# A change to a kernel

A Trainium2 kernel in raw Bass. Each change is traced through the code before it is run; then its result is given, and at the end why.

## The inputs

From the reference program:

~~~python
kernel_name = 'mk_sandwich_d1_jaxref_r8_51b853'
_drawn_inputs = setup_inputs
def setup_inputs(seed: int=0):
    np.random.seed(seed)
    _w = jnp.asarray
    def _L0_attn_setup():
        import jax, jax.numpy as jnp
        import numpy as np
        import math
        D_MODEL = 128
        NUM_HEADS = 16
        D_HEAD = D_MODEL // NUM_HEADS
        BATCH = 4
        SEQ = 256
        def _trunc_normal(key, shape, sd):
            return sd * jax.random.truncated_normal(key, -3.0, 3.0, shape, dtype=jnp.float32)
        key = jax.random.key(seed)
        kx, kq, kk, kv, ko = jax.random.split(key, 5)
        sd = (2.0 / (NUM_HEADS * D_HEAD + D_MODEL)) ** 0.5
        x = jax.random.normal(kx, (BATCH, SEQ, D_MODEL), dtype=jnp.float32)
        WQ = _trunc_normal(kq, (NUM_HEADS, D_HEAD, D_MODEL), sd)
        WK = _trunc_normal(kk, (NUM_HEADS, D_HEAD, D_MODEL), sd)
        WV = _trunc_normal(kv, (NUM_HEADS, D_HEAD, D_MODEL), sd)
        WO = _trunc_normal(ko, (NUM_HEADS, D_MODEL, D_HEAD), sd)
        return {'x': x, 'WQ': WQ, 'WK': WK, 'WV': WV, 'WO': WO}
    _L0_attn_in = _L0_attn_setup()
    def _L0_ffn_setup():
        import jax, jax.numpy as jnp
        import numpy as np
        E, D, F = (8, 128, 512)
        B, S = (4, 256)
        def _layernorm(x, g, b, eps=1e-05):
            mu = jnp.mean(x, axis=-1, keepdims=True)
            var = jnp.var(x, axis=-1, keepdims=True)
            return (x - mu) * jax.lax.rsqrt(var + eps) * g + b
        key = jax.random.key(seed)
        ks = jax.random.split(key, 5)
        return {'input_features': jax.random.normal(ks[0], (B, S, D), jnp.float32), 'centroids': jax.random.normal(ks[1], (E, D), jnp.float32) * 0.1, 'ln_g': jnp.ones((E, D), jnp.float32), 'ln_b': jnp.zeros((E, D), jnp.float32), 'w1': jax.random.normal(ks[2], (E, F, D), jnp.float32) * (1.0 / np.sqrt(D).astype(np.float32)), 'b1': jnp.zeros((E, F), jnp.float32), 'w2': jax.random.normal(ks[3], (E, D, F), jnp.float32) * (1.0 / np.sqrt(F).astype(np.float32)), 'b2': jnp.zeros((E, D), jnp.float32)}
    _L0_ffn_in = _L0_ffn_setup()
    _d = {'L0_attn_x': _L0_attn_in['x'], 'L0_attn_WQ': _L0_attn_in['WQ'], 'L0_attn_WK': _L0_attn_in['WK'], 'L0_attn_WV': _L0_attn_in['WV'], 'L0_attn_WO': _L0_attn_in['WO'], 'L0_ffn_centroids': _L0_ffn_in['centroids'], 'L0_ffn_ln_g': _L0_ffn_in['ln_g'], 'L0_ffn_ln_b': _L0_ffn_in['ln_b'], 'L0_ffn_w1': _L0_ffn_in['w1'], 'L0_ffn_b1': _L0_ffn_in['b1'], 'L0_ffn_w2': _L0_ffn_in['w2'], 'L0_ffn_b2': _L0_ffn_in['b2']}
    _x0 = _d['L0_attn_x']
    _d['L0_attn_x'] = jax.random.normal(jax.random.fold_in(jax.random.key(seed), 1), (16, 256, 128), dtype=_x0.dtype)
    del _x0
    return _d
def setup_inputs(seed=0):
    import zlib
    import numpy as np
    out = dict(_drawn_inputs(seed))
    spreads = {'L0_ffn_ln_g': (1.0, 0.2),
     'L0_ffn_ln_b': (0.0, 0.368),
     'L0_ffn_b1': (0.0, 0.375),
     'L0_ffn_b2': (0.0, 0.271)}
    factors = {}
    for name, (base, spread) in spreads.items():
        noise = np.random.default_rng([zlib.crc32(name.encode()), seed]).standard_normal(out[name].shape)
        drawn = base * np.exp(spread * noise) if base else spread * noise
        out[name] = jnp.asarray(drawn.astype(out[name].dtype))
    for name, factor in factors.items():
        out[name] = (out[name] * factor).astype(out[name].dtype)
    return out
~~~

## The kernel

This version passes the check below. Parts that the changes do not touch are left out, as marked.

~~~python
from contextlib import ExitStack
import numpy as np
import concourse.bass as bass
from concourse import mybir
ALU = mybir.AluOpType
ACT = mybir.ActivationFunctionType
AX_X = mybir.AxisListType.X
F32 = mybir.dt.float32
BF16 = mybir.dt.bfloat16
I32 = mybir.dt.int32
U32 = mybir.dt.uint32
P = 128
EPS = 1e-5
NEG = -1e30
class Nth:
    def __init__(self, k, trip=None, unroll=1):
        self.k, self.trip, self.unroll = k, trip, unroll
    def plus(self, n):
        return Nth(self.k + n, self.trip, self.unroll)
    def times(self, a, b=0):
        return a * self.k + b if self.trip is None else self.trip * (self.unroll * a) + (a * self.k + b)
    def turns(self, ring, a, b=0):
        here = a * (self.k // ring) + b
        return here if self.trip is None else self.trip * (self.unroll // ring * a) + here
    def slot(self, ring):
        assert self.trip is None or self.unroll % ring == 0
        return self.k % ring
    def follows(self, n):
        return self.k >= n
    def pick(self, table, width=1, step=1, b=0):
        at = self.times(step, b)
        if self.trip is None:
            return table[:, at:at + width]
        return table[:, bass.ds(at, width)]
def sandwich_kernel(nc, x, attn_w, w1t, w2t, ln_cols, b1_cols, b2, cent_t, out):
    B, SEQ, D = x.shape
    NH = 16
    DH = D // NH
    E, _, F = w1t.shape
    NT = B * SEQ // P
    FC = F // P
    NG = NH // 4
    SCALE = float(DH) ** -0.5
    ST = NT + E
    ROW = D + 1
    SP1 = F + 2 + FC
    assert D == P and SEQ == 2 * P and B % 2 == 0
    RING = 3
    UB, UT = 3, 4
# ... lines 50 to 52 left out
    z_dram = nc.dram_tensor("z_rows", (NT * P + ST * P, D), F32, kind="Internal").ap()
    qk_dram = nc.dram_tensor("qk_parts", (RING, 2, 3, DH, NH, SEQ), BF16, kind="Internal").ap()
    sh_dram = nc.dram_tensor("shift_rows", (RING, 2, 2, 8 * SEQ), BF16, kind="Internal").ap()
    with ExitStack() as ctx:
# ... lines 57 to 62 left out
        wat = sb("wat", [P, 4, D])
        w1_tab = sb("w1_tab", [P, E, SP1])
        w2_tab = sb("w2_tab", [P, E * FC * D])
        b2_tab = sb("b2_tab", [P, E * D])
        cent = sb("cent", [P, E])
# ... lines 68 to 70 left out
        before = sb("before", [P, P], BF16)
        onesb = sb("onesb", [P, P], BF16)
        mhalf = sb("mhalf", [P, NT])
        x_all = sb("x_all", [P, NT, D])
        late = sb("late", [P, NT * (D + ROW)])
        f_all = late[:, 0:NT * D].rearrange("p (t d) -> p t d", d=D)
        pay = late[:, NT * D:].rearrange("p (t d) -> p t d", d=ROW)
        fill = late[:, 0:ST * ROW].rearrange("p (t d) -> p t d", d=ROW)
        mvx = sb("mvx", [P, NT, 2])
        vex = sb("vex", [P, NT])
        rsx = sb("rsx", [P, NT])
        stx = sb("stx", [P, NT, 6])
        xn = sb("xn", [P, RING, 2, D])
# ... lines 84 to 99 left out
        yb = sb("yb", [P, RING, 2, D])
        yn = sb("yn", [P, 2, D])
        fb = sb("fb", [P, 2, D])
# ... lines 103 to 107 left out
        aff = sb("aff", [P, NT, E])
# ... lines 109 to 112 left out
        down = sb("down", [P, E])
        steps = sb("steps", [P, NT])
        slots = sb("slots", [P, ST])
        ntile = sb("ntile", [P, 4, E])
        tstart = sb("tstart", [P, E])
# ... lines 118 to 123 left out
        def carve(table, *shapes):
            flat = table[:].rearrange("p a b c d -> p (a b c d)" if len(table.shape) == 5 else
                                      "p a b c -> p (a b c)" if len(table.shape) == 4 else "p a b -> p (a b)")
            at, views = 0, []
            for shape in shapes:
                n = int(np.prod(shape))
                view = flat[:, at:at + n]
# ... lines 131 to 135 left out
                at += n
            return views
        hot, base, cnt, above, over = carve(p0, (NT, E), (NT, E), (2, NT, E), (E, NT), (ST, E))
        (hot_words,) = carve(p1, (NT * E // 2,))
        hotb = hot_words.bitcast(BF16).rearrange("p (t e) -> p t e", e=E)
        xs, w1s, nT, hs = carve(vaug, (4, ROW), (2, SP1), (2, P), (2, FC, P))
        (zo,) = carve(oT, (4, D))
        ids = sb("ids", [P, 4], I32)
        z_all = aug[:, 0:2 * NT * D].bitcast(F32).rearrange("p (t d) -> p t d", d=D)
        mvz = sb("mvz", [P, NT, 2])
        stz = sb("stz", [P, NT, 6])
        vez = sb("vez", [P, NT])
        rsz = sb("rsz", [P, NT])
        nbz = sb("nbz", [P, NT])
        S = ps("S", [P, 2, 512])
        ST0 = ps("ST0", [P, 4, SEQ])
# ... lines 152 to 158 stand in the diff
                 "ln_st ln_ag ln_ve ln_rs yn_d x2_d f_d fc_d pay_d fT_r fT_d aff_r aff_d id_in "
                 "ex_d hot_d cnt_r rt pos_d scat w1_d id_d xsT_r nT_d h_r ha_d hd_d z_r zo_d "
                 "zf_d st_z agg_z ve_z rs_z nb_z zn_d out_w tl").split()
        s = {n: sem(n) for n in names}
        qk_w = [sem(f"qk_w{p}") for p in range(RING)]
# ... lines 164 to 171 left out
        LAST = B - 1
        def part(p, c):
            return qkp[:, p, c:6 - c:5 - 2 * c, :]
        def hidden(p, c):
            return S[:, p, c * P:(c + 1) * P] if c < FC // 2 else ST0[:, 2 * p:2 * p + 2].rearrange("p a n -> p (a n)")[
                :, (c - FC // 2) * P:(c - FC // 2 + 1) * P]
        def wait_fixed(eng, name, value):
            if not isinstance(value, int):
                value = eng.compute_val(value)
            eng.wait_ge(s["consts"], 1)
            eng.wait_ge(name, value)
        def iterations(eng, step):
            first = UB + 1
            trips = (B - 3 - first) // UB
            for i in range(first):
                step(Nth(i))
            with eng.Fori(0, trips) as trip:
                for k in range(UB):
                    step(Nth(first + k, trip, UB))
            for i in range(first + trips * UB, B + 3):
                step(Nth(i))
        def tiles(eng, step):
            for k in range(-2, UT):
                step(Nth(k))
            with eng.Fori(0, ST // UT - 2) as trip:
                for k in range(UT):
                    step(Nth(UT + k, trip, UT))
            for k in range(ST - UT, ST):
                step(Nth(k))
        def at(i, stage):
            b = i.plus(stage)
            return b if 0 <= b.k <= LAST else None
# ... lines 204 to 212 stand in the diff
                if b.follows(RING):
                    wait_fixed(sp, aug_in[p], b.turns(RING, 96))
                sp.dma_start(qk_dram[p].rearrange("s c d h t -> (d h) (s c) t"), qkp[:, p]).then_inc(qk_w[p], 16)
            def parts_in(b):
                p = b.slot(RING)
                wait_fixed(sp, qk_w[p], b.turns(RING, 16, 16))
                if b.follows(RING):
                    wait_fixed(sp, s["st1_r"], b.times(NG, -NG * (RING - 1)))
                row = 0
                for n in (3, 2, 1):
                    rows = n * DH
                    sp.dma_start(qaug[row:row + rows, p], qk_dram[p, 0, 0:n].rearrange("c d h t -> (c d) h t"))\
                        .then_inc(aug_in[p], 16)
                    sp.dma_start(kaug[row:row + rows, p], qk_dram[p, 1, 3 - n:3].rearrange("c d h t -> (c d) h t"))\
                        .then_inc(aug_in[p], 16)
                    row += rows
            def shift(b, half):
                p = b.slot(RING)
                wait_fixed(sp, s["sh_d"], b.times(2, half + 1))
                if b.follows(RING):
                    wait_fixed(sp, sh_in[half], b.times(16, -16 * (RING - 1)))
                sp.dma_start(sh_dram[p, half].rearrange("c (r t) -> (c r) t", t=P), nmT[:, p, half])\
                    .then_inc(sh_w[half], 16)
                wait_fixed(sp, sh_w[half], b.times(16, 16))
                if b.follows(RING):
                    wait_fixed(sp, s["st1_r"], b.times(NG, -NG * (RING - 1)))
                sp.dma_start(qaug[SHIFT:P, p, 8 * half:8 * half + 8],
                             sh_dram[p, half].rearrange("c (h t) -> c h t", t=SEQ)).then_inc(sh_in[half], 16)
            parts_out(Nth(0))
            sp.wait_ge(s["qzero"], 1)
            sp.wait_ge(s["kone"], 1)
            parts_in(Nth(0))
            parts_out(Nth(1))
            sp.wait_ge(s["qzero"], 3)
            sp.wait_ge(s["kone"], 3)
# ... lines 248 to 267 stand in the diff
                        .then_inc(s["w_ffn"], 16)
                if i.k == 1:
                    sp.wait_ge(s["ids_r"], 3)
                    sp.dma_start(xs_dram.rearrange("(t p) d -> p t d", p=P), fill[:, :, :]).then_inc(s["zero_w"], 16)
            iterations(sp, step)
            sp.wait_ge(s["scat"], 16 * NT)
            def rows_in(t):
                p = t.slot(4)
                if t.follows(4):
                    wait_fixed(sp, s["id_d"], t.times(1, -3))
                    wait_fixed(sp, s["xsT_r"], t.times(1, -3))
                if t.trip is None:
# ... lines 280 to 282 left out
                sp.dma_start(xs[:, p], src).then_inc(xs_in[p], 16)
            for t in range(UT):
                rows_in(Nth(t))
            with sp.Fori(0, ST // UT - 1) as trip:
                for k in range(UT):
                    rows_in(Nth(UT + k, trip, UT))
            for p in range(4):
                sp.wait_ge(z_sc[p], 4 * ST)
            for c in range(NT // 4):
                sp.dma_start(z_all[:, 4 * c:4 * c + 4, :],
                             z_dram[4 * c * P:4 * (c + 1) * P, :].rearrange("(t p) d -> p t d", p=P)).then_inc(z_in[c], 16)
            ov = out.rearrange("b (t p) d -> p (b t) d", p=P)
            for c in range(NT // 4):
                sp.wait_ge(s["out_w"], c + 1)
                sp.dma_start(ov[:, 4 * c:4 * c + 4, :], x_all[:, 4 * c:4 * c + 4, :]).then_inc(out_s, 16)
            sp.wait_ge(out_s, 16 * (NT // 4))
        @block.gpsimd
        def _(pool):
            g = nc.gpsimd
            two_ones = float(np.array([0x3F803F80], np.uint32).view(np.float32)[0])
            g.memset(ident[:, :], 0.0).then_inc(s["pmem"], 1)
            g.memset(mhalf[:, :], -0.5).then_inc(s["consts"], 1)
            pool.wait_ge(s["pmem"], 1)
            g.affine_select(out=ident[:, :], in_=ident[:, :], compare_op=ALU.not_equal, fill=1.0, base=0,
# ... lines 307 to 313 stand in the diff
            g.memset(onesb[:, :], 1.0).then_inc(s["consts"], 1)
            g.tensor_copy(identb[:, :], ident[:, :]).then_inc(s["consts"], 1)
            pool.wait_ge(s["pmem"], 3)
            g.affine_select(out=causal[:, :, :], in_=causal[:, :, :], compare_op=ALU.is_ge, fill=NEG, base=0,
                            pattern=[[0, 4], [-1, P]], channel_multiplier=1).then_inc(s["consts"], 1)
            g.affine_select(out=before[:, :], in_=before[:, :], compare_op=ALU.is_gt, fill=0.0, base=0,
                            pattern=[[1, P]], channel_multiplier=-1).then_inc(s["consts"], 1)
            def low(b):
                p = b.slot(RING)
                pool.wait_ge(s["mid_d"], b.times(1, 1))
                if b.follows(RING):
                    pool.wait_ge(qk_w[p], b.turns(RING, 16))
                g.tensor_tensor(part(p, 2), res1[:, :, :], part(p, 1), op=ALU.subtract).then_inc(s["parts_d"], 1)
# ... lines 327 to 335 left out
            def power(b, n):
                pool.wait_ge(s["ln_ve"], b.times(3, n + 1))
                g.tensor_tensor(rs_ln[:, n], ve_ln[:, n], mhalf[:, 0:2], op=ALU.pow).then_inc(s["ln_rs"], 1)
            low(Nth(0))
            g.memset(kaug[:, 1].bitcast(F32), two_ones).then_inc(s["kone"], 1)
# ... lines 341 to 347 stand in the diff
                   allow_small_or_imprecise_dtypes=True).then_inc(s["consts"], 1)
            g.iota(steps[:, :], [[P, NT]], base=0, channel_multiplier=0,
                   allow_small_or_imprecise_dtypes=True).then_inc(s["consts"], 1)
            g.iota(slots[:, :], [[1, ST]], base=0, channel_multiplier=0,
                   allow_small_or_imprecise_dtypes=True).then_inc(s["consts"], 1)
# ... lines 353 to 358 stand in the diff
                    select(t, 0)
                if t:
# ... lines 361 to 368 stand in the diff
                    power(ln, 1)
                if t:
# ... lines 371 to 376 stand in the diff
                    g.tensor_copy(pay[:, :, D:ROW].bitcast(I32).rearrange("p t o -> p (t o)"), tokid[:, :])\
                        .then_inc(s["id_in"], 1)
            iterations(pool, step)
            pool.wait_ge(s["pay_d"], B)
# ... lines 381 to 390 left out
            for t in range(UT):
                rows_out(Nth(t))
            with pool.Fori(0, ST // UT - 1) as trip:
                for k in range(UT):
                    rows_out(Nth(UT + k, trip, UT))
            for c in range(NT // 4):
                q = slice(4 * c, 4 * c + 4)
                pool.wait_ge(s["ve_z"], c + 1)
                g.tensor_tensor(rsz[:, q], vez[:, q], mhalf[:, 0:4], op=ALU.pow).then_inc(s["rs_z"], 1)
                if c >= 1:
                    q = slice(4 * c - 4, 4 * c)
                    pool.wait_ge(s["zn_d"], c)
                    g.tensor_tensor(x_all[:, q], x_all[:, q], f_all[:, q], op=ALU.add).then_inc(s["out_w"], 1)
            q = slice(NT - 4, NT)
            pool.wait_ge(s["zn_d"], NT // 4)
            g.tensor_tensor(x_all[:, q], x_all[:, q], f_all[:, q], op=ALU.add).then_inc(s["out_w"], 1)
        @block.scalar
        def _(act):
            a = nc.scalar
            def xnT_out(b):
                p = b.slot(RING)
                act.wait_ge(s["xnT_r"], b.times(1, 1))
                if b.follows(RING):
                    act.wait_ge(s["v_r"], b.times(1, 1 - RING))
                a.activation(xnT[:, p], M[:, 0:SEQ], ACT.Copy).then_inc(s["xnT_d"], 1)
            def high(b):
                p = b.slot(RING)
                act.wait_ge(s["qk_r"], b.times(1, 1))
                if b.follows(RING):
                    act.wait_ge(qk_w[p], b.turns(RING, 16))
                a.activation(part(p, 0), M[:, :].rearrange("p (s t) -> p s t", s=2), ACT.Copy).then_inc(s["hi_d"], 1)
            def middle(b):
                p = b.slot(RING)
                act.wait_ge(s["r1_d"], b.times(1, 1))
                a.activation(part(p, 1), res1[:, :, :], ACT.Copy).then_inc(s["mid_d"], 1)
            def shift_out(b, half):
                act.wait_ge(s["shT_r"], b.times(2, half + 1))
                if b.follows(RING):
                    act.wait_ge(sh_w[half], b.times(16, 16 * (1 - RING)))
                a.activation(nmT[:, b.slot(RING), half], M[:, 0:P // 2].bitcast(BF16)[0:32, 0:P], ACT.Copy).then_inc(s["sh_d"], 1)
            def v_out(b):
# ... lines 432 to 435 left out
                else:
                    act.wait_ge(s["vones"], p + 1)
                a.activation(vaug[:, p, :, :, 0:DH], M[:, 0:SEQ].rearrange("p (t h d) -> p t h d", t=2, d=DH),
                             ACT.Copy).then_inc(s["v_d"], 1)
            def exp_near(i, gr):
                act.wait_ge(s["st0_r"], i.times(NG, gr + 1))
                if i.k > 0 or gr >= 2:
                    act.wait_ge(s["pv"], i.times(NG, gr - 1))
                a.activation(p0[:, gr % 2], ST0[:, :, :], ACT.Exp, scale=SCALE).then_inc(s["exp0"], 1)
            def exp_far(i, gr):
                act.wait_ge(s["st1_r"], i.times(NG, gr + 1))
                a.activation(p1[:, gr % 2], ST1[:, :, :], ACT.Exp, scale=SCALE).then_inc(s["exp1"], 1)
            def o_out(i, half):
                act.wait_ge(s["pv"], i.times(NG, 2 * half + 2))
                if i.follows(1):
                    act.wait_ge(s["otr_r"], i.times(2))
                a.activation(oT[:, 2 * half:2 * half + 2], O[:, half], ACT.Copy).then_inc(s["o_ev"], 1)
# ... lines 453 to 462 left out
            def f_copy(i):
                act.wait_ge(s["f_d"], i.times(1, 1))
                if i.k == 0:
                    act.wait_ge(s["zero_w"], 16)
                a.activation(i.pick(f_all, 2, 2), fb[:, :, :], ACT.Copy).then_inc(s["fc_d"], 1)
            def fT_out(i):
                act.wait_ge(s["fT_r"], i.times(1, 1))
                if i.follows(1):
                    act.wait_ge(s["aff_r"], i.times(1))
                a.activation(fT[:, :, :], M[:, 0:SEQ].rearrange("p (t n) -> p t n", t=2), ACT.Copy).then_inc(s["fT_d"], 1)
            def aff_out(i):
                act.wait_ge(s["aff_r"], i.times(1, 1))
                a.activation(i.pick(aff, 2, 2), M[:, 0:2 * E].rearrange("p (t e) -> p t e", e=E), ACT.Copy).then_inc(s["aff_d"], 1)
            for n in (0, 1):
                xnT_out(Nth(n))
                high(Nth(n))
# ... lines 479 to 517 stand in the diff
                    onT_out(old)
                if t:
# ... lines 520 to 525 stand in the diff
            def enter(t):
                p = t.slot(2)
                act.wait_ge(s["w1_d"], t.times(1, 1))
                act.wait_ge(s["xsT_r"], t.times(1, 1))
                if t.follows(2):
                    act.wait_ge(s["h_r"], t.times(2, -2))
                a.activation(nT[:, p], (M, ST1[:, 0])[p][:, 0:P], ACT.Identity, scale=w1s[:, p, F:F + 1],
                             bias=w1s[:, p, F + 1:F + 2]).then_inc(s["nT_d"], 1)
            def relu(t):
# ... lines 535 to 538 left out
                for c in range(FC // 2):
                    last = a.activation(hs[:, p, c], hidden(p, c), ACT.Relu, bias=w1s[:, p, F + 2 + c:F + 3 + c])
# ... lines 541 to 553 left out
        def _(pe):
            mm = nc.tensor.matmul
            m_free = [[]]
            def take_m():
                for name, value in m_free[0]:
                    pe.wait_ge(s[name], value)
            def transpose_x(b):
                take_m()
                pe.wait_ge(s["xn_r"], b.times(1, 1))
                for t in (0, 1):
                    last = nc.tensor.transpose(M[:, t * P:(t + 1) * P], xn[:, b.slot(RING), t], ident[:, :])
                last.then_inc(s["xnT_r"], 1)
                m_free[0] = [("xnT_d", b.times(1, 1))]
            def project_qk(b):
                take_m()
                pe.wait_ge(s["xnT_d"], b.times(1, 1))
                for w in (0, 1):
                    last = mm(M[:, w * SEQ:(w + 1) * SEQ], wat[:, w], xnT[:, b.slot(RING)], start=True, stop=True)
                last.then_inc(s["qk_r"], 1)
                m_free[0] = [("hi_d", b.times(1, 1)), ("r1_d", b.times(1, 1))]
            def project_v(b):
# ... lines 575 to 579 left out
                m_free[0] = [("v_d", b.times(1, 1))]
            def transpose_shift(b, half):
                take_m()
                pe.wait_ge(s["nm_d"], b.times(2, half + 1))
                nc.tensor.transpose(M[:, 0:P // 2].bitcast(BF16)[0:32, 0:P],
                                    nmp[:, b.slot(RING), half].rearrange("p c r -> p (c r)"), identb[:, :]).then_inc(s["shT_r"], 1)
                m_free[0] = [("sh_d", b.times(2, half + 1))]
            def scores_by_query(b, gr, u):
                p = b.slot(RING)
                n = 3 * gr + u
                if n == 0:
                    pe.wait_ge(aug_in[p], b.turns(RING, 96, 96))
                if b.k > 0 or n >= 2:
                    pe.wait_ge(s["red"], b.times(12, n - 1))
                bank = S[:, n % 2]
                q, k = qaug[0:SHIFT, p], kaug[0:SHIFT, p]
                if u == 0:
                    mm(bank, identb[:, :], causal[:, :, :], start=True, stop=False)
                    for j in range(4):
                        h = 4 * gr + j
                        last = mm(bank[:, j * P:(j + 1) * P], q[:, h, 0:P], k[:, h, 0:P], start=False, stop=(j == 3))
                else:
                    mm(bank.rearrange("p (j c n) -> p j c n", j=2, c=2)[:, :, 1], identb[:, :], causal[:, 0:2],
                       start=True, stop=False)
                    for j in range(2):
                        h = 4 * gr + 2 * (u - 1) + j
                        for kb in (0, 1):
                            last = mm(bank[:, j * SEQ + kb * P:j * SEQ + (kb + 1) * P], q[:, h, P:SEQ],
                                      k[:, h, kb * P:(kb + 1) * P], start=False, stop=(j == 1 and kb == 1))
                last.then_inc(s["s_r"], 1)
# ... lines 610 to 642 left out
            def transpose_o(i, qb):
# ... lines 644 to 648 left out
                m_free[0] = [("on_d", i.times(2, qb + 1))]
            def transpose_on(i):
# ... lines 651 to 655 left out
                m_free[0] = [("onT_d", i.times(1, 1))]
            def project_o(i):
                take_m()
                for qb in (0, 1):
                    last = mm(M[:, qb * P:(qb + 1) * P], onT[:, qb * P:(qb + 1) * P], wat[:, 3], start=True, stop=True)
                last.then_inc(s["y_r"], 1)
                m_free[0] = [("y_d", i.times(1, 1))]
            def transpose_f(i):
                take_m()
                pe.wait_ge(s["f_d"], i.times(1, 1))
                for t in (0, 1):
                    last = nc.tensor.transpose(M[:, t * P:(t + 1) * P], fb[:, t], ident[:, :])
                last.then_inc(s["fT_r"], 1)
                m_free[0] = [("fT_d", i.times(1, 1))]
            def affinities(i):
# ... lines 671 to 677 stand in the diff
                m_free[0] = [("aff_d", i.times(1, 1))]
            pe.wait_ge(s["consts"], 2)
            pe.wait_ge(s["w_attn"], 16)
            for n in (0, 1):
                transpose_x(Nth(n))
# ... lines 683 to 705 stand in the diff
                        transpose_shift(nxt, 0)
                    if gr == 3 and old:
                        transpose_on(old)
                    if t:
# ... lines 710 to 735 stand in the diff
            mm(M[:, 0:NT * E], before[:, :], hb, start=True, stop=True)
            mm(M[:, NT * E:2 * NT * E], onesb[:, :], hb, start=True, stop=True).then_inc(s["cnt_r"], 1)
            pe.wait_ge(s["rt"], 1)
            def enter(t):
                p = t.slot(2)
# ... lines 741 to 743 left out
                nc.tensor.transpose((M, ST1[:, 0])[p][:, 0:P], xs[:, t.slot(4), 0:D], ident[:, :]).then_inc(s["xsT_r"], 1)
            def up(t):
                p = t.slot(2)
                pe.wait_ge(s["nT_d"], t.times(1, 1))
                for c in range(FC):
# ... lines 749 to 753 left out
            def down_(t):
                p = t.slot(2)
                if t.trip is None:
                    e = pe.value_load(eidx[0:1, t.k:t.k + 1], min_val=0, max_val=E - 1)
                else:
                    e = pe.value_load(eidx[0:1, bass.ds(t.times(1), 1)], min_val=0, max_val=E - 1)
# ... lines 760 to 762 left out
                for c in range(FC):
                    if c == FC // 2:
                        pe.wait_ge(s["hd_d"], t.times(1, 1))
                    last = mm(O[:, p, 0, 0:D], hs[:, p, c], w2_tab[:, bass.ds(e * (FC * D) + c * D, D)],
                              start=(c == 0), stop=(c == FC - 1))
# ... lines 768 to 777 left out
        def _(dve):
            v = nc.vector
            def x_stats(lo, hi, n):
                for t in range(lo, hi):
                    last = v.bn_stats(stx[:, t], x_all[:, t])
                last.then_inc(s["st_x"], 1)
                dve.wait_ge(s["st_x"], n)
                for t in range(lo, hi):
                    last = v.bn_aggr(mvx[:, t], stx[:, t])
                last.then_inc(s["agg_x"], 1)
                dve.wait_ge(s["agg_x"], n)
# ... lines 789 to 795 stand in the diff
            def normalise_x(b):
                p = b.slot(RING)
                if b.follows(RING):
                    dve.wait_ge(s["xnT_r"], b.times(1, 1 - RING))
                for t in (0, 1):
                    src = b.pick(x_all, 1, 2, t).rearrange("p o d -> p (o d)")
                    last = v.tensor_scalar(xn[:, p, t], src, b.pick(mvx, 1, 2, t)[:, :, 0], b.pick(rsx, 1, 2, t),
                                           ALU.subtract, ALU.mult)
                last.then_inc(s["xn_r"], 1)
            def residue(b):
                dve.wait_ge(s["hi_d"], b.times(1, 1))
                if b.follows(1):
                    dve.wait_ge(s["parts_d"], b.times(1))
                v.tensor_tensor(res1[:, :, :], M[:, :].rearrange("p (s t) -> p s t", s=2), part(b.slot(RING), 0),
                                ALU.subtract).then_inc(s["r1_d"], 1)
# ... lines 811 to 838 left out
            def ln_src(b, n):
                if n == 0:
                    return lambda t: yb[:, b.slot(RING), t]
                if n == 1:
                    return lambda t: b.pick(x_all, 1, 2, t).rearrange("p o d -> p (o d)")
# ... lines 844 to 866 left out
            def add_y(b):
                dve.wait_ge(s["yn_d"], b.times(1, 1))
                xb = b.pick(x_all, 2, 2)
                v.tensor_tensor(xb, xb, yn[:, :, :], ALU.add).then_inc(s["x2_d"], 1)
            dve.wait_ge(s["rs_x"], 1)
            normalise_x(Nth(0))
            normalise_x(Nth(1))
            v.memset(qaug[:, 1].bitcast(F32), 0.0).then_inc(s["qzero"], 1)
# ... lines 875 to 882 stand in the diff
            v.memset(vaug[:, 1, :, :, DH:DH + 1], 1.0).then_inc(s["vones"], 1)
            v.memset(vaug[:, 2, :, :, DH:DH + 1], 1.0).then_inc(s["vones"], 1)
            for gr in range(NG):
                for u in range(3):
# ... lines 887 to 895 stand in the diff
                    maxima(nxt, 0, 0)
                if l3:
                    if l3.k == 0:
                        dve.wait_ge(s["zero_w"], 16)
                    ln_apply(l3, 2, lambda t: l3.pick(pay, 1, 2, t).rearrange("p o d -> p (o d)")[:, 0:D], "pay_d")
                if l2:
                    ln_stats(l2, 0)
                if nxt:
                    maxima(nxt, 0, 1)
                if l2:
                    ln_aggregate(l2, 0)
                if nxt:
# ... lines 908 to 915 stand in the diff
                    divide(old, 0)
                if nxt:
                    maxima(nxt, 1, 1)
                if l2:
                    if l2.follows(1):
                        dve.wait_ge(s["x2_d"], l2.times(1))
                    ln_apply(l2, 0, lambda t: yn[:, t], "yn_d")
                if old:
                    divide(old, 1)
# ... lines 925 to 927 left out
                if l2:
                    add_y(l2)
                if nxt:
                    maxima(nxt, 2, 0)
                if l2:
                    ln_stats(l2, 1)
                if nxt:
                    maxima(nxt, 2, 1)
                if l2:
                    ln_aggregate(l2, 1)
                if nxt:
                    maxima(nxt, 2, 2)
                if l2:
                    ln_variance(l2, 1)
# ... lines 942 to 944 left out
                if l2:
                    if l2.follows(1):
                        dve.wait_ge(s["fT_r"], l2.times(1))
                        dve.wait_ge(s["fc_d"], l2.times(1))
                    ln_apply(l2, 1, lambda t: fb[:, t], "f_d")
                    ln_stats(l2, 2)
                if nxt:
                    maxima(nxt, 3, 2)
                if l2:
                    ln_aggregate(l2, 2)
                if nxt:
# ... lines 956 to 961 stand in the diff
                chain[0] += 1
                ins.then_inc(s["tl"], 1)
                dve.wait_ge(s["tl"], chain[0])
            dve.wait_ge(s["aff_d"], B)
            dve.wait_ge(s["consts"], 9)
            link(v.tensor_reduce(amax[:, :], aff[:, :, :], op=ALU.max, axis=AX_X))
            by_t = amax[:, :].unsqueeze(2).to_broadcast([P, NT, E])
            link(v.tensor_tensor(hot[:, :, :], aff[:, :, :], by_t, ALU.is_equal))
            link(v.tensor_tensor(hot[:, :, :], hot[:, :, :], down[:, :].unsqueeze(1).to_broadcast([P, NT, E]), ALU.mult))
            link(v.tensor_reduce(key[:, :], hot[:, :, :], op=ALU.max, axis=AX_X))
            link(v.tensor_tensor(hot[:, :, :], hot[:, :, :], key[:, :].unsqueeze(2).to_broadcast([P, NT, E]), ALU.is_equal))
            v.tensor_copy(hotb[:, :, :], hot[:, :, :]).then_inc(s["hot_d"], 1)
            dve.wait_ge(s["cnt_r"], 1)
            v.tensor_copy(base[:, :, :], M[:, 0:NT * E].rearrange("p (t e) -> p t e", e=E))
            link(v.tensor_copy(cnt[:, 0], M[:, NT * E:2 * NT * E].rearrange("p (t e) -> p t e", e=E)))
# ... lines 977 to 983 left out
            link(v.tensor_tensor(above[:, :, :], cnt[:, cur, NT - 1].unsqueeze(2).to_broadcast([P, E, NT]),
                                 steps[:, :].unsqueeze(1).to_broadcast([P, E, NT]), ALU.is_gt))
            link(v.tensor_reduce(ntile[:, 0], above[:, :, :], op=ALU.add, axis=AX_X))
            tcur, n = 0, 1
            while n < E:
                v.tensor_copy(ntile[:, tcur + 1, 0:n], ntile[:, tcur, 0:n])
                link(v.tensor_tensor(ntile[:, tcur + 1, n:E], ntile[:, tcur, n:E], ntile[:, tcur, 0:E - n], ALU.add))
# ... lines 991 to 993 left out
            link(v.tensor_tensor(base[:, :, :], base[:, :, :], tstart[:, :].unsqueeze(1).to_broadcast([P, NT, E]), ALU.add))
# ... lines 995 to 997 left out
            link(v.tensor_tensor(over[:, :, :], slots[:, :].unsqueeze(2).to_broadcast([P, ST, E]),
                                 ntile[:, tcur].unsqueeze(1).to_broadcast([P, ST, E]), ALU.is_ge))
            link(v.tensor_reduce(esel[:, :], over[:, :, :], op=ALU.add, axis=AX_X))
            link(v.tensor_scalar(esel[:, :], esel[:, :], float(E - 1), None, ALU.min))
            v.tensor_copy(eidx[:, :], esel[:, :]).then_inc(s["rt"], 1)
            dve.wait_ge(s["ex_d"], 1)
# ... lines 1004 to 1010 stand in the diff
            def weights(t):
                p = t.slot(2)
                e = expert(t)
                if t.follows(2):
# ... lines 1015 to 1017 left out
                v.tensor_copy(w1s[:, p], w1_tab[:, bass.ds(e, 1), :].rearrange("p o n -> p (o n)")).then_inc(s["w1_d"], 1)
            def relu(t):
# ... lines 1020 to 1024 left out
                for c in range(FC // 2, FC):
                    last = v.tensor_scalar(hs[:, p, c], hidden(p, c), w1s[:, p, F + 2 + c:F + 3 + c], 0.0, ALU.add, ALU.max)
                last.then_inc(s["hd_d"], 1)
            def leave(t):
# ... lines 1029 to 1033 left out
                v.tensor_copy(ids[:, q:q + 1], xs[:, q, D:ROW].bitcast(I32)).then_inc(s["id_d"], 1)
                dve.wait_ge(s["z_r"], t.times(1, 1))
                v.tensor_tensor(zo[:, q], O[:, t.slot(2), 0, 0:D], b2_tab[:, bass.ds(e * D, D)], ALU.add).then_inc(s["zo_d"], 1)
# ... lines 1037 to 1069 left out
def kernel(L0_attn_x, L0_attn_WQ, L0_attn_WK, L0_attn_WV, L0_attn_WO, L0_ffn_centroids, L0_ffn_ln_g, L0_ffn_ln_b,
# ... lines 1071 to 1078 left out
    w1t = np.asarray(L0_ffn_w1).transpose(0, 2, 1)
    w2t = np.asarray(L0_ffn_w2).reshape(e, d, f // 128, 128).transpose(3, 0, 2, 1).reshape(128, -1)
    ln_cols = np.stack([np.asarray(L0_ffn_ln_g), np.asarray(L0_ffn_ln_b)], axis=-1).transpose(1, 0, 2)
    b1_cols = np.asarray(L0_ffn_b1).reshape(e, f // 128, 128).transpose(2, 0, 1)
    arrays = {"x": L0_attn_x, "attn_w": attn_w, "w1t": w1t, "w2t": w2t, "ln_cols": ln_cols, "b1_cols": b1_cols,
              "b2": L0_ffn_b2, "cent_t": np.asarray(L0_ffn_centroids).T}
# ... lines 1085 to 1093 left out
~~~

## The check

Each version is built for the chip and then run in the instruction-level simulator with its race detector on. The run must end, and the outputs must be finite and agree with the reference within bounds. A version can fail by a data race, a semaphore race, a deadlock, NaN or inf, wrong values, a read of memory that it has not written, or a refusal by the build. The simulator fills memory that was never written with NaN and refuses most reads of bytes that still belong to an earlier tile. The race detector takes semaphore waits and drains, with what follows from them, as order. Queue order serves between TensorE's matmuls and transposes, except in the row-tile case below; on another engine it does not order a compute instruction's write after an earlier compute instruction's read, whatever the distance. It also counts as data races, when nothing orders them, two engines on one PSUM bank and 32-partition quadrant, reads included; two matmuls from different row tiles of one tiling mode into one bank and quadrant; and two Pool instructions in which different Q7 cores both read or both write the same 16 partitions, the cores being counted from each operand's start partition. A wait on an engine's compute instruction covers its earlier compute instructions. Most reads of SBUF or PSUM bytes last written under another tensor's name are refused, padding included.

## Change 1, to the kernel above

~~~diff
--- before.py
+++ after.py
@@ -152,7 +152,7 @@
         ST1 = ps("ST1", [P, 4, P])
         O = ps("O", [P, 2, 2, SEQ])
         M = ps("M", [P, 512])
-        names = ("w_attn w_ffn x_in x_rest qzero kone zero_w ids_r consts pmem dmem vmem vones "
+        names = ("w_attn w_cent w_ffn x_in x_rest qzero kone zero_w ids_r consts pmem dmem vmem vones "
                  "st_x agg_x ve_x rs_x xn_r xnT_r xnT_d qk_r hi_d r1_d mid_d parts_d "
                  "v_r v_d s_r red nm_hi nm_d shT_r sh_d st0_r st1_r exp0 exp1 sel0 sel1 pv o_ev "
                  "otr_r rden_d on_d onT_r onT_d y_r y_d "
@@ -204,9 +204,9 @@
         @block.sync
         def _(sp):
             xv = x.rearrange("b (t p) d -> p (b t) d", p=P)
-            sp.dma_start(x_all[:, 0:4, :], xv[:, 0:4, :]).then_inc(s["x_in"], 16)
+            sp.dma_start(x_all[:, 0:2 * RING, :], xv[:, 0:2 * RING, :]).then_inc(s["x_in"], 16)
             sp.dma_start(wat[:, :, :], attn_w.rearrange("k p n -> p k n")).then_inc(s["w_attn"], 16)
-            sp.dma_start(x_all[:, 4:NT, :], xv[:, 4:NT, :]).then_inc(s["x_rest"], 16)
+            sp.dma_start(x_all[:, 2 * RING:NT, :], xv[:, 2 * RING:NT, :]).then_inc(s["x_rest"], 16)
             def parts_out(b):
                 p = b.slot(RING)
                 wait_fixed(sp, s["parts_d"], b.times(1, 1))
@@ -248,20 +248,21 @@
             parts_in(Nth(1))
             shift(Nth(0), 0)
             def step(i):
+                if b := at(i, 2):
+                    parts_out(b)
                 if b := at(i, 0):
                     shift(b, 1)
+                if b := at(i, 2):
+                    parts_in(b)
                 if b := at(i, 1):
                     shift(b, 0)
-                if b := at(i, 2):
-                    parts_out(b)
-                    parts_in(b)
-                if i.k < 4:
-                    for e in (2 * i.k, 2 * i.k + 1):
-                        sp.dma_start(w1_tab[:, e, 0:F], w1t[e]).then_inc(s["w_ffn"], 16)
-                        sp.dma_start(w2_tab[:, e * FC * D:(e + 1) * FC * D], w2t[:, e * FC * D:(e + 1) * FC * D])\
-                            .then_inc(s["w_ffn"], 16)
+                if i.trip is None and i.k < B:
+                    e = i.k if i.k < UB + 1 else i.k - (B - E)
+                    sp.dma_start(w1_tab[:, e, 0:F], w1t[e]).then_inc(s["w_ffn"], 16)
+                    sp.dma_start(w2_tab[:, e * FC * D:(e + 1) * FC * D], w2t[:, e * FC * D:(e + 1) * FC * D])\
+                        .then_inc(s["w_ffn"], 16)
                 if i.k == 0:
-                    sp.dma_start(cent[:, :], cent_t).then_inc(s["w_ffn"], 16)
+                    sp.dma_start(cent[:, :], cent_t).then_inc(s["w_cent"], 16)
                     sp.dma_start(w1_tab[:, :, F:F + 2], ln_cols).then_inc(s["w_ffn"], 16)
                     sp.dma_start(w1_tab[:, :, F + 2:SP1], b1_cols).then_inc(s["w_ffn"], 16)
                     sp.dma_start(b2_tab[:, :], b2.rearrange("(o e) d -> o (e d)", o=1).to_broadcast([P, E * D]))\
@@ -307,7 +308,7 @@
                             pattern=[[-1, P]], channel_multiplier=1).then_inc(s["consts"], 1)
             pool.wait_ge(s["consts"], 2)
             pool.wait_ge(s["ve_x"], 1)
-            g.tensor_tensor(rsx[:, 0:4], vex[:, 0:4], mhalf[:, 0:4], op=ALU.pow).then_inc(s["rs_x"], 1)
+            g.tensor_tensor(rsx[:, 0:2 * RING], vex[:, 0:2 * RING], mhalf[:, 0:2 * RING], op=ALU.pow).then_inc(s["rs_x"], 1)
             g.memset(kaug[:, 0].bitcast(F32), two_ones).then_inc(s["kone"], 1)
             g.memset(causal[:, :, :], 0.0).then_inc(s["pmem"], 1)
             g.memset(before[:, :], 1.0).then_inc(s["pmem"], 1)
@@ -341,7 +342,7 @@
             g.memset(kaug[:, 2].bitcast(F32), two_ones).then_inc(s["kone"], 1)
             low(Nth(1))
             pool.wait_ge(s["ve_x"], 2)
-            g.tensor_tensor(rsx[:, 4:NT], vex[:, 4:NT], mhalf[:, 4:NT], op=ALU.pow).then_inc(s["rs_x"], 1)
+            g.tensor_tensor(rsx[:, 2 * RING:NT], vex[:, 2 * RING:NT], mhalf[:, 2 * RING:NT], op=ALU.pow).then_inc(s["rs_x"], 1)
             g.iota(tokid[:, :], [[P, NT]], base=0, channel_multiplier=1).then_inc(s["ids_r"], 1)
             g.iota(dumpid[:, :], [[P, ST]], base=NT * P, channel_multiplier=1).then_inc(s["dmem"], 1)
             g.iota(down[:, :], [[-1, E]], base=E, channel_multiplier=0,
@@ -353,6 +354,7 @@
             g.memset(fill[:, :, 0:D], 0.0).then_inc(s["ids_r"], 1)
             pool.wait_ge(s["dmem"], 1)
             g.tensor_copy(fill[:, :, D:ROW].bitcast(I32).rearrange("p t o -> p (t o)"), dumpid[:, :]).then_inc(s["ids_r"], 1)
+            low(Nth(2))
             def step(i):
                 t, ln = at(i, 0), at(i, -2)
                 if t:
@@ -361,8 +363,6 @@
                     select(t, 1)
                 if ln:
                     power(ln, 0)
-                if b := at(i, 2):
-                    low(b)
                 if t:
                     select(t, 2)
                 if ln:
@@ -371,6 +371,8 @@
                     select(t, 3)
                 if ln:
                     power(ln, 2)
+                if b := at(i, 3):
+                    low(b)
                 if i.k == 3:
                     pool.wait_ge(s["zero_w"], 16)
                     pool.wait_ge(s["ids_r"], 1)
@@ -479,39 +481,40 @@
                 middle(Nth(n))
                 if n == 0:
                     v_out(Nth(n))
+            xnT_out(Nth(2))
             shift_out(Nth(0), 0)
+            high(Nth(2))
+            middle(Nth(2))
             def step(i):
-                t, new, nxt, old, ln = at(i, 0), at(i, 2), at(i, 1), at(i, -1), at(i, -3)
+                t, new, nxt, old, ln = at(i, 0), at(i, 3), at(i, 1), at(i, -1), at(i, -3)
                 if t:
                     exp_near(t, 0)
+                    shift_out(t, 1)
+                    exp_far(t, 0)
+                if old:
+                    o_out(old, 1)
+                if ln:
+                    fT_out(ln)
+                if t:
+                    exp_near(t, 1)
+                if ln:
+                    f_copy(ln)
+                if t:
+                    exp_far(t, 1)
+                if ln:
+                    aff_out(ln)
+                if t:
+                    exp_near(t, 2)
+                if nxt:
+                    shift_out(nxt, 0)
+                if t:
+                    exp_far(t, 2)
                 if new:
                     xnT_out(new)
                 if t:
-                    exp_far(t, 0)
-                    shift_out(t, 1)
-                if old:
-                    o_out(old, 1)
-                if new:
-                    high(new)
-                if t:
-                    exp_near(t, 1)
-                    exp_far(t, 1)
-                if new:
-                    middle(new)
-                if ln:
-                    f_copy(ln)
-                    fT_out(ln)
-                if t:
-                    exp_near(t, 2)
-                if nxt:
-                    shift_out(nxt, 0)
-                if t:
-                    exp_far(t, 2)
                     o_out(t, 0)
                 if nxt:
                     v_out(nxt)
-                if ln:
-                    aff_out(ln)
                 if t:
                     exp_near(t, 3)
                 if old:
@@ -520,6 +523,9 @@
                     exp_far(t, 3)
                 if old:
                     y_out(old)
+                if new:
+                    high(new)
+                    middle(new)
             iterations(act, step)
             act.wait_ge(s["hot_d"], 1)
             a.activation(eneg[:, :], amax[:, :], ACT.Exp, scale=-1.0).then_inc(s["ex_d"], 1)
@@ -671,7 +677,7 @@
                 take_m()
                 pe.wait_ge(s["fT_d"], i.times(1, 1))
                 if i.k == 0:
-                    pe.wait_ge(s["w_ffn"], 16 * (2 * E + 4))
+                    pe.wait_ge(s["w_cent"], 16)
                 for t in (0, 1):
                     last = mm(M[:, t * E:(t + 1) * E], fT[:, t], cent[:, :], start=True, stop=True)
                 last.then_inc(s["aff_r"], 1)
@@ -683,23 +689,28 @@
                 project_qk(Nth(n))
                 if n == 0:
                     project_v(Nth(n))
+            transpose_x(Nth(2))
             pe.wait_ge(s["consts"], 6)
             for gr in range(NG):
                 for u in range(3):
                     scores_by_query(Nth(0), gr, u)
                 if gr == 1:
                     transpose_shift(Nth(0), 0)
+                if gr == 2:
+                    project_qk(Nth(2))
             def step(i):
-                t, new, nxt, old, ln = at(i, 0), at(i, 2), at(i, 1), at(i, -1), at(i, -3)
-                if UB < i.k < B + 2:
+                t, new, nxt, old, ln = at(i, 0), at(i, 3), at(i, 1), at(i, -1), at(i, -3)
+                if UB < i.k < B - 2:
+                    m_free[0] = [("hi_d", i.times(1, 3)), ("r1_d", i.times(1, 3))]
+                elif B - 2 <= i.k < B + 2:
                     m_free[0] = [("y_d", i.times(1, -1))]
                 for gr in range(NG):
                     if t:
                         scores_near(t, gr)
                     if nxt:
                         scores_by_query(nxt, gr, 0)
-                    if gr == 0 and new:
-                        transpose_x(new)
+                    if gr == 0 and t:
+                        transpose_shift(t, 1)
                     if gr == 1 and old:
                         transpose_o(old, 0)
                     if gr == 2 and nxt:
@@ -710,26 +721,26 @@
                         scores_far(t, gr)
                     if nxt:
                         scores_by_query(nxt, gr, 1)
-                    if gr == 0 and t:
-                        transpose_shift(t, 1)
                     if gr == 0 and old:
                         weigh_values(old, 3)
                     if gr > 0 and t:
                         weigh_values(t, gr - 1)
+                    if gr == 0 and ln:
+                        transpose_f(ln)
                     if gr == 1 and old:
                         transpose_o(old, 1)
+                    if gr == 2 and new:
+                        transpose_x(new)
+                    if gr == 3 and old:
+                        project_o(old)
+                    if nxt:
+                        scores_by_query(nxt, gr, 2)
+                    if gr == 1 and ln:
+                        affinities(ln)
                     if gr == 2 and nxt:
                         project_v(nxt)
-                    if nxt:
-                        scores_by_query(nxt, gr, 2)
-                    if gr == 0 and new:
+                    if gr == 3 and new:
                         project_qk(new)
-                    if gr == 1 and ln:
-                        transpose_f(ln)
-                    if gr == 2 and ln:
-                        affinities(ln)
-                    if gr == 3 and old:
-                        project_o(old)
             iterations(pe, step)
             pe.wait_ge(s["hot_d"], 1)
             hb = hotb[:, :, :].rearrange("p t e -> p (t e)")
@@ -789,7 +800,7 @@
                 v.tensor_scalar_add(vex[:, lo:hi], mvx[:, lo:hi, 1], EPS).then_inc(s["ve_x"], 1)
             v.memset(qaug[:, 0].bitcast(F32), 0.0).then_inc(s["qzero"], 1)
             dve.wait_ge(s["x_in"], 16)
-            x_stats(0, 4, 1)
+            x_stats(0, 2 * RING, 1)
             v.memset(vaug[:, 0], 0.0).then_inc(s["vmem"], 1)
             dve.wait_ge(s["vmem"], 1)
             v.memset(vaug[:, 0, :, :, DH:DH + 1], 1.0).then_inc(s["vones"], 1)
@@ -875,8 +886,9 @@
             residue(Nth(0))
             v.memset(qaug[:, 2].bitcast(F32), 0.0).then_inc(s["qzero"], 1)
             residue(Nth(1))
+            normalise_x(Nth(2))
             dve.wait_ge(s["x_rest"], 16)
-            x_stats(4, NT, 2)
+            x_stats(2 * RING, NT, 2)
             v.memset(vaug[:, 1], 0.0)
             v.memset(vaug[:, 2], 0.0).then_inc(s["vmem"], 1)
             dve.wait_ge(s["vmem"], 2)
@@ -887,9 +899,11 @@
                     maxima(Nth(0), gr, u)
                 if gr % 2:
                     shift_parts(Nth(0), gr // 2)
+                if gr == 2:
+                    residue(Nth(2))
             dve.wait_ge(s["rs_x"], 2)
             def step(i):
-                new, nxt, old, l2, l3 = at(i, 2), at(i, 1), at(i, -1), at(i, -2), at(i, -3)
+                new, nxt, old, l2, l3 = at(i, 3), at(i, 1), at(i, -1), at(i, -2), at(i, -3)
                 if new:
                     normalise_x(new)
                 if nxt:
@@ -908,8 +922,6 @@
                     maxima(nxt, 0, 2)
                 if l2:
                     ln_variance(l2, 0)
-                if new:
-                    residue(new)
                 if nxt:
                     maxima(nxt, 1, 0)
                 if old:
@@ -956,6 +968,8 @@
                     shift_parts(nxt, 1)
                 if l2:
                     ln_variance(l2, 2)
+                if new:
+                    residue(new)
             iterations(dve, step)
             chain = [0]
             def link(ins):
@@ -1004,7 +1018,7 @@
             link(v.tensor_scalar_add(eneg[:, :], eneg[:, :], 1.0))
             link(v.reciprocal(alpha[:, :], eneg[:, :]))
             dve.wait_ge(s["rt"], 1)
-            dve.wait_ge(s["w_ffn"], 16 * (2 * E + 4))
+            dve.wait_ge(s["w_ffn"], 16 * (2 * E + 3))
             def expert(t):
                 src = eidx[0:1, t.k:t.k + 1] if t.trip is None else eidx[0:1, bass.ds(t.times(1), 1)]
                 return dve.value_load(src, min_val=0, max_val=E - 1)
~~~

### Trace

1. The hunks in order:
- Names: adds semaphore `w_cent`.
- SP loads: `x_all` splits at tile 6 (`2 * RING`) instead of 4.
- SP step: `parts_out(i+2)` goes first, then `shift(i,1)`, `parts_in(i+2)`, `shift(i+1,0)`. The expert loads into `w1_tab`/`w2_tab` run one expert per step under `i.trip is None and i.k < B`. `cent` signals `w_cent`.
- Pool: the `rsx` powers split at 6. `low(Nth(2))` enters the prologue, and `low` becomes `at(i, 3)` at the step's end.
- ACT: a prologue for batch 2, `new = at(i, 3)`, and the PSUM `M` consumers reordered.
- PE: `affinities` waits on `w_cent`. Batch 2 gets a prologue, `M` users are reordered, and `m_free` at step entry changes.
- DVE: `x_stats` splits at 6, `normalise_x(2)` and `residue(2)` enter the prologue, `residue(new)` moves to the step's end, and the `w_ffn` wait becomes `16 * (2 * E + 3)`.

2. Sizes. x is (16, 256, 128), so B = 16, NT = 32, E = 8 and NG = 4. `M[:, NT * E:2 * NT * E]` ends at column 512, which fits `M` exactly. With UB = 3, `first` = 4 and `trips` = (16-3-4)//3 = 3. Unrolled steps are 0..3, the `Fori` covers 4..12, and the tail is 13..18.

3. Early x. `x_in` now brings tiles 0..5, `x_stats(0, 6, 1)` reads those, and the Pool power writes `rsx[:, 0:6]` under `ve_x` 1. `mhalf` has 32 columns. `normalise_x(Nth(2))` reads tiles 4 and 5 behind DVE's `rs_x` ≥ 1. `normalise_x(3)` in step 0 needs tiles 6 and 7, and `dve.wait_ge(s["rs_x"], 2)` precedes the loop. No uninitialised read here.

4. Does the batch 2 prologue lock up? PE issues `transpose_x(2)`, scores for groups 0 and 1, `transpose_shift(0,0)`, group 2, `project_qk(2)`, group 3. ACT runs `xnT_out(2)`, `shift_out(0,0)`, `high(2)`, `middle(2)`, the same `M` order. DVE does `shift_parts(0,0)` after group 1 and `residue(2)` after group 2's maxima. That waits for `hi_d` 3 and `parts_d` 2, and `low(1)` supplies the latter. `middle(2)` gives `mid_d` 3 for `low(2)`. Every wait has an earlier producer.

5. `M` order in a middle step, i = 7 (new 10, nxt 8, old 6, ln 4). PE: shift(7,1), transpose_f(4), transpose_o(6,0), transpose_o(6,1), affinities(4), shift(8,0), transpose_x(10), project_v(8), transpose_on(6), project_o(6), project_qk(10). ACT: shift_out(7,1), fT_out(4), aff_out(4), shift_out(8,0), xnT_out(10), v_out(8), onT_out(6), y_out(6), high(10), with DVE dividing for transpose_o between. The orders agree, and `take_m` guards each reuse of the bank.

6. Is `m_free` right at step entry? At i = 7 the last user was `project_qk(9)`, needing `hi_d` and `r1_d` at 10, and `i.times(1, 3)` gives 10. The branch holds for 4..13; at 13 the last user is `project_qk(15)`, value 16 = 13+3. At 14, step 13 has no new batch and ended with `project_o(12)`, needing `y_d` 13 = i-1. At 17, `project_o(15)` needs 16. Step 18 inherits `aff_d` from `affinities(14)`. All agree.

7. Ring reuse with the earlier `new`. `xnT_out(10)` overwrites slot 1, last read by `project_v(7)` in step 6; it waits for `v_r` ≥ 10-2 = 8, which is that increment. `normalise_x(10)` waits for `xnT_r` ≥ 8, i.e. `transpose_x(7)`. `high(10)` waits for `qk_w[1]` ≥ 16*3 = 48, which is `parts_out(1)`, `(4)` and `(7)` complete. `residue(10)` waits for `parts_d` ≥ 10, so `low(9)` has finished with `res1`. These orders are complete.

8. Can SP's new order block? At i = 7, `parts_out(9)` waits for `parts_d` 10, given by `low(9)` at the end of Pool step 6. That needs only step 6 work: `project_qk(9)`, `high(9)`, `residue(9)`, `middle(9)`. `parts_in(9)` waits for `st1_r` ≥ 28, all far scores through batch 6. `shift(7,1)` precedes it and `transpose_shift(7,1)` is in PE's group 0. No cycle appears in the printed lines; the bodies of `scores_near` and `scores_far` are left out.

9. DVE and `transpose_f`: `ln_apply(l2, 1)` at i = 7 waits for `fT_r` and `fc_d` ≥ 5, from `transpose_f(4)` and `f_copy(4)` in the same step. Their producer waits on `f_d` ≥ 5, reached in DVE step 6. Closed. `cent` has its own full wait, `w_cent` 16.

10. Which experts get loaded? Under `i.trip is None and i.k < B`, steps 0, 1, 2, 3 give e = 0, 1, 2, 3. Steps 4..12 carry a trip, so they load nothing. Tail steps 13, 14, 15 give `i.k - (B - E)` = 5, 6, 7. Steps 16..18 fail `i.k < B`. Expert 4 would need step 12, but that is the third slot of the third trip. So e = 4 is never loaded.

11. Count on `w_ffn`. Seven experts times two DMAs is 14, plus `ln_cols`, `b1_cols` and `b2_tab` makes 17, or 272. DVE waits for `16 * (2 * E + 3)` = 304. The old count was 16 + 4 = 20, matching its constant 320, so the printed increments account for the whole semaphore. The `cent` removal explains 320 to 304, and the missing expert leaves 32 short.

12. Consequence. After routing, DVE stops at `dve.wait_ge(s["w_ffn"], 304)`, before `weights(t)` can raise `w1_d`. ACT's `enter` waits for `w1_d` ≥ 1, PE's `up` waits for `nT_d`, and SP ends up waiting on `z_sc`. Nothing later adds to `w_ffn`. The unwritten `w1_tab` and `w2_tab` parts of expert 4 are not reached, because the wait stands before their use.

13. Weighing: the pipeline shift closes wherever its lines are printed. The short count on `w_ffn` holds on every schedule and comes before any read of the missing weights. The forecast is a hang at DVE's `w_ffn` wait.

Verdict before the run: it deadlocks (chance of passing: 2 in 100).

### Result

The version deadlocked.

~~~text
DeadlockException: Deadlock detected!
simulate(): machine quiescent with 21 timeline(s) still parked — deadlock:
  The program has branches, so an instruction said to be still to come may never run.
  Core 0: DVE is stuck at I-6285 (TensorLoad, kernel.py:1024): w_ffn (Sem102) is 272 and must be >= 304. Everything found on this core that adds to it has run; SP I-457 (DMACopy, kernel.py:262) is the last in program order.
  Core 0: SP is stuck at I-475 (EventSemaphore, just before kernel.py:284): id_d (Sem170) is 0 and must be >= 1. DVE I-6353 (TensorCopy, kernel.py:1048) would add 1, but comes 25 instructions after I-6285, where DVE is stuck; 11 more instructions would add to it.
  Core 0: PE is stuck at I-4224 (Matmult, kernel.py:762): nT_d (Sem172) is 0 and must be >= 1. ACT I-1854 (Activation, kernel.py:538) would add 1, but comes 1 instruction after I-1853, where ACT is stuck; 11 more instructions would add to it.
  Core 0: PL is stuck at I-1087 (RegisterMove, just before kernel.py:391): zo_d (Sem177) is 0 and must be >= 1. DVE I-6355 (TensorTensor, kernel.py:1050) would add 1, but comes 27 instructions after I-6285, where DVE is stuck; 11 more instructions would add to it.
  Core 0: ACT is stuck at I-18
~~~

## Trying a fix

Steps 10 and 11 found it: expert 4 is never loaded, so DVE's `w_ffn` stays at 272 instead of 304; SP, PE and PL wait downstream, and ACT's entry is cut. The repair needs one more unrolled step, step 16, with tail experts 4 to 7.

~~~diff
--- before.py
+++ after.py
@@ -257,6 +257,6 @@
                 if b := at(i, 1):
                     shift(b, 0)
-                if i.trip is None and i.k < B:
-                    e = i.k if i.k < UB + 1 else i.k - (B - E)
+                if i.trip is None and i.k <= B:
+                    e = i.k if i.k < UB + 1 else i.k - (B - E + 1)
                     sp.dma_start(w1_tab[:, e, 0:F], w1t[e]).then_inc(s["w_ffn"], 16)
                     sp.dma_start(w2_tab[:, e * FC * D:(e + 1) * FC * D], w2t[:, e * FC * D:(e + 1) * FC * D])\
~~~

Steps 0 to 3 load experts 0 to 3, and steps 13 to 16 give 16 - 9 = 7 down to 13 - 9 = 4. Sixteen loads and three tables make 19 * 16 = 304, the full wait, before any table read. Step 16 adds no wait on SP and no buffer. The remaining risk is a race or wrong values in the expert phase, or wrong values in the reordered batches, which the hang hid; the printed waits for the reordering close. Chance of passing: 88 in 100.

The patched version passed the check.

The run confirms that the count reaches 304 and that the version passes in the simulator; the patched version was not run on a chip. The patch cures the fault: expert 4's weights are really loaded, and no wait is loosened. It gives up no part of the change. "The repair needs one more unrolled step" is too strong: one head step could load two experts, as each of steps 0 to 3 did before the change.

## Why change 1 failed

A wait for at least a count passes only when its semaphore reaches that value. With the change, the code's increments to `w_ffn` add up to 272 against a wait for 304, and the message reports the same two numbers. Before the change, steps 0 to 3 loaded two experts each, all ahead of SP's `Fori`, so no expert depended on a step inside it. A chip would hang too (not run): the Trainium skill's page on debugging hangs lists an unsatisfiable semaphore wait among the usual causes.

The trace in hindsight. The forecast was right, and steps 10 and 11 decided it. One clause of step 12 is false. It says "SP ends up waiting on `z_sc`"; SP stops earlier, in `rows_in` for tile 4, at its wait on `id_d`. Step 8 rested partly on the left-out bodies of `scores_near` and `scores_far`, and steps 4, 5 and 7 partly on those of `shift_parts`, `transpose_o` and `project_v`. The result shows DVE past its pipeline loop and into the code after routing, so the reordered steps did not block there. The patched version keeps the same reorder and passes, which closes those doubts in the simulator.

To carry over. When loads are spread over the unrolled head and tail of a loop, list the index that each emitted step produces, check that every table entry appears once, and multiply the increments out against the final wait.
